# Four-layer graph neural network over a dense edge-count matrix

A Trainium2 kernel in raw Bass, and a series of changes to it. Each change is traced through the code, then its result is given.

The kernel first builds edge counts for 98 groups of 32 destination nodes in PSUM; ScalarE copies each group into fp32 and bf16 staging buffers and SP stores them to DRAM, two buffers in turn over 49 passes. Later phases (attention, gated, convolution, mean) stream count rows from DRAM, and the last three multiply them on PE against `hn` split into three bf16 parts in `G`. ScalarE and VectorE empty the PSUM banks, and GpSimd computes the powers of -0.5 for the norms. Most SBUF views are word ranges of one `arena` that phases reuse. Each phase is its own `nc.Block()`, and inside it counted semaphores order the engines, with `link` making an engine wait for its own last instruction.

## The inputs

The reference program's inputs, by name, type and shape:

~~~text
x: float32 [3125, 128]
src: int32 [103125]
dst: int32 [103125]
edge_type_9: int32 [103125]
L0_gnn_W: float32 [128, 128]
L0_gnn_a_src: float32 [4, 32]
L0_gnn_a_dst: float32 [4, 32]
L0_gnn_bias: float32 [128]
L0_gnn_gamma: float32 [128]
L0_gnn_beta: float32 [128]
L1_gnn_W_msg: float32 [128, 128]
L1_gnn_b_msg: float32 [128]
L1_gnn_edge_embed: float32 [9, 128]
L1_gnn_W_ih: float32 [384, 128]
L1_gnn_W_hh: float32 [384, 128]
L1_gnn_b_ih: float32 [384]
L1_gnn_b_hh: float32 [384]
L2_gnn_W_mlp: float32 [128, 128]
L2_gnn_b_mlp: float32 [128]
L2_gnn_gamma1: float32 [128]
L2_gnn_beta1: float32 [128]
L2_gnn_W_conv: float32 [128, 128]
L2_gnn_b_conv: float32 [128]
L2_gnn_gamma2: float32 [128]
L2_gnn_beta2: float32 [128]
L3_gnn_W1: float32 [128, 128]
L3_gnn_b1: float32 [128]
L3_gnn_W2: float32 [128, 128]
L3_gnn_b2: float32 [128]
L3_gnn_W3: float32 [128, 128]
L3_gnn_b3: float32 [128]
~~~

## The kernel

This version passes the check below. Parts that the changes do not touch are left out, as marked.

~~~python
import numpy as np
import concourse.bass as bass
from concourse import mybir
from contextlib import ExitStack
F32 = mybir.dt.float32
BF16 = mybir.dt.bfloat16
I32 = mybir.dt.int32
I16 = mybir.dt.int16
ALU = mybir.AluOpType
ACT = mybir.ActivationFunctionType
AX = mybir.AxisListType
P = 128
N, D, E = 3125, 128, 103125
H, C = 4, 32
NTYPE = 9
ET = 125
NE = E // ET
EP, EJ = 75, 11
Q = 4
R = 784
S = Q * R
GD = P // Q
NG = S // GD
U = 3
PADE = 4
NT = 25
SP_ = NT * P
TAIL = N - (NT - 1) * P
STAIL = S - (NT - 1) * P
CW = 512
NC7 = 7
CHUNKS = [(c * CW, min(CW, S - c * CW)) for c in range(NC7)]
TG = 5
EPS = 1e-5
BIG = 1e30
TINY = 2.0 ** -60
SLOPE = 0.2
BF16_MAX_COUNT = 256.0
NEG_HUGE = -3.0e38
def gnn_program(nc, t, out, dbg):
    ctx = ExitStack()
    with ctx:
        def sb(name, shape, dt):
            return ctx.enter_context(nc.sbuf_tensor(name, shape, dt))
        def sem(name):
            return ctx.enter_context(nc.semaphore(name))
        scratch = "ExternalOutput" if dbg else "Internal"
        def dram(name, shape, dt):
            return nc.dram_tensor(name, shape, dt, kind=scratch).ap()
        count32 = dram("count32", (NG * P, R), F32)
        count16 = dram("count16", (NG * P, R), BF16)
        turned16 = dram("turned16", (S, S), BF16)
        bounds_d = dram("bounds_d", (2, NE), F32)
        win_d = dram("win_d", (NG, 2), I32)
        types_d = dram("types_d", (NTYPE, S), F32)
        hn_d = dram("hn_d", (SP_, D), F32)
        rows32 = count32.rearrange("(d q) r -> d (q r)", q=Q)
        rows16 = count16.rearrange("(d q) r -> d (q r)", q=Q)
        AW = 38400
        arena = sb("arena", [P, AW], F32)
        def ar(a, shape, dt=F32, parts=P, pb=0):
            n = int(np.prod(shape)) * mybir.dt.size(dt)
            assert n % 4 == 0 and a + n // 4 <= AW, (a, shape)
            v = arena[pb:pb + parts, a:a + n // 4]
            if dt != F32:
                v = v.bitcast(dt)
            if len(shape) == 2:
                v = v.rearrange("p (a b) -> p a b", b=shape[1])
            if len(shape) == 3:
                v = v.rearrange("p (a b c) -> p a b c", b=shape[1], c=shape[2])
            return v
# ... lines 72 to 77 left out
        typ = ar(25472, [NE + PADE], F32, ET)
        Y = ar(26304, [NE + PADE + 1, NTYPE + 1], BF16, ET)
        A = [ar(30460 + 64 * i, [P], BF16, ET) for i in range(U)]
        B = [ar(30656 + 392 * i, [R], BF16, ET) for i in range(U)]
        stage32 = [ar(31840 + 784 * i, [R]) for i in range(2)]
        stage16 = [ar(33408 + 392 * i, [R], BF16) for i in range(2)]
        ovf_junk = [ar(34592 + 392 * i, [R], BF16) for i in range(2)]
        tb = ar(0, [2, NE + 1], F32, NG)
        cov = ar(1700, [NE + 1], F32, NG)
        iota_t = ar(2600, [NE + 1], F32, NG)
        iota_i = ar(3500, [NE + 1], I32, NG)
        iota128 = ar(4400, [P], I16, ET)
        iota_g = ar(4500, [P], I16, ET)
# ... lines 91 to 96 left out
        L = ar(19200, [SP_])
# ... lines 98 to 109 left out
        G = ar(15872, [NT, 3, D], BF16)
        FA, FB, FC = ar(20672, [SP_]), ar(23872, [SP_]), ar(27072, [SP_])
# ... lines 112 to 114 left out
        DB = ar(0, [SP_])
        TT = ar(35200, [SP_], F32, NTYPE)
# ... lines 117 to 120 left out
        PT = [sb(f"PT{i}", [P, TG * P], F32) for i in range(2)]
# ... lines 122 to 128 left out
        WT = sb("WT", [P, 12, D], F32)
        WW = sb("WW", [P, D + 2 * H], F32)
# ... lines 131 to 160 left out
        ps = ctx.enter_context(nc.psum_tensor("ps", [P, 8, CW], F32))
# ... lines 162 to 165 left out
        def link(eng, which, ins):
            chain[which] += 1
            ins.then_inc(s_chain[which], 1)
            eng.wait_ge(s_chain[which], chain[which])
        NPASS = NG // 2
        def halves(x):
            return x.rearrange("p (h n) -> p h n", h=2)
        def phase_counts():
# ... lines 174 to 181 left out
            with nc.Block() as block:
                @block.sync
                def _(sp):
                    for k, n in enumerate(("src", "dst", "edge_type_9")):
                        sp.dma_start(e_int[:, k, :], t[n].rearrange("(p e) -> p e", p=EP)).then_inc(edges_in, 16)
                    sp.wait_ge(bounds_ready, 1)
                    sp.dma_start(bounds_d.rearrange("k (p j) -> p k j", p=EP), tlo[:, :, :]).then_inc(bounds_st, 16)
                    sp.wait_ge(bounds_st, 16)
                    sp.dma_start(tb[:, :, 0:NE], bounds_d.partition_broadcast(NG)).then_inc(bounds_in, 16)
                    sp.wait_ge(win_ready, 1)
                    sp.dma_start(win_d, win_i[:, :]).then_inc(win_st, 16)
                    sp.wait_ge(win_st, 16)
                    sp.dma_start(wins[0:1, :], win_d.rearrange("(o g) k -> o (g k)", o=1)).then_inc(win_in, 16)
                    with sp.Fori(0, NPASS) as m:
                        for b in range(2):
                            rows = bass.ds((m * 2 + b) * P, P)
                            sp.wait_ge(staged[b], m + 2)
                            for dst, st in ((count32, stage32), (count16, stage16)):
                                sp.dma_start(dst[rows, :], st[b]).then_inc(stored[b], 16)
                    for b in range(2):
                        sp.wait_ge(stored[b], 32 * (NPASS + 1))
                @block.gpsimd
                def _(pool):
                    link(pool, "pool", gp.memset(ones[:, :], 1.0))
                    gp.affine_select(out=ident[:, :], in_=ones[:, :], compare_op=ALU.is_equal, fill=0.0, base=0,
                                     pattern=[[-1, P]], channel_multiplier=1)
                    gp.memset(onesb[:, :], 1.0)
                    gp.iota(iota_i[:, 0:NE], [[1, NE]], base=0, channel_multiplier=0)
                    gp.iota(grp_i[:, :], [[1, 1]], base=0, channel_multiplier=GD)
                    gp.iota(it9i[:, :], [[1, NTYPE]], base=0, channel_multiplier=0)
                    gp.iota(iota_g, [[1, P]], base=-P, channel_multiplier=0)
                    gp.iota(iotaR, [[1, R]], base=0, channel_multiplier=0).then_inc(consts, 1)
                @block.tensor
                def _(pe):
# ... lines 216 to 244 left out
                    with pe.Fori(0, NPASS) as m:
                        for b in range(2):
# ... lines 247 to 251 left out
                            turn(hi - U, b, False, True)
                            pt.matmul(ps[0:1, 7, 0:1], onesb[:, 0:1], onesb[:, 0:1], start=True, stop=True).then_inc(group_done[b], 1)
                @block.scalar
                def _(act):
                    for b in range(2):
                        act.sem_inc(staged[b], 1)
                        act.sem_inc(stored[b], 32)
                    with act.Fori(0, NPASS) as m:
                        for b in range(2):
                            act.wait_ge(group_done[b], m + 1)
                            act.wait_ge(stored[b], m * 32 + 32)
                            counts = ps[:, 3 * b:3 * b + 2, 0:R // 2]
                            a.activation(halves(stage32[b]), counts, ACT.Copy)
                            a.activation(halves(stage16[b]), counts, ACT.Copy)
                            a.activation(halves(ovf_junk[b]), counts, ACT.Relu, bias=neg1[:, 0:1],
                                         accum_out=ovf[:, bass.ds(m * 2 + b, 1)])
                            a.activation(Traw[:, bass.ds(m * 2 + b, 1), :].rearrange("p o k -> p (o k)"), ps[:, 3 * b + 2, 0:NTYPE],
                                         ACT.Copy).then_inc(staged[b], 1)
                @block.vector
                def _(dve):
                    dve.wait_ge(edges_in, 48)
# ... lines 273 to 276 left out
                    for k in (2, 3):
                        link(dve, "dve", v.tensor_scalar(e_key, e_f[:, 0, :], float(k * R), None, ALU.is_ge))
                        link(dve, "dve", v.tensor_tensor(e_t, e_t, e_key, ALU.add))
                    link(dve, "dve", v.scalar_tensor_tensor(e_f[:, 0, :], e_t, -float(R), e_f[:, 0, :], ALU.mult, ALU.add))
                    link(dve, "dve", v.scalar_tensor_tensor(e_key, e_f[:, 1, :], float(Q), e_t, ALU.mult, ALU.add))
                    v.tensor_scalar(e_f[:, 2, :], e_f[:, 2, :], 0.0, float(NTYPE - 1), ALU.max, ALU.min).then_inc(split_ready, 1)
                    v.memset(neg1[:, 0:1], -BF16_MAX_COUNT)
                    v.memset(tiny[:, :], TINY)
                    v.memset(key[:, NE:], -1.0)
                    v.memset(rem[:, NE:], 0.0)
                    v.memset(typ[:, NE:], 0.0)
                    k = 0
                    for dst in (key, rem, typ):
# ... lines 290 to 326 left out
                    with dve.Fori(0, NG) as g:
# ... lines 328 to 332 left out
                        with dve.Fori(lo, hi, U) as tt:
# ... lines 334 to 339 left out
                            dve.reg_add(turn_reg, turn_reg, 1)
        def layer_stats(dve, y, root_in, root_out, n):
            for k in range(NT):
                v.bn_stats(bn6[:, k, :], y[:, k, :])
# ... lines 344 to 346 left out
            link(dve, "dve", last)
            v.tensor_scalar(rstd[:, :], mv[:, :, 1], EPS, None, ALU.add).then_inc(root_in, 1)
            dve.wait_ge(root_out, n)
        def over_features(ap):
            return ap.unsqueeze(2).to_broadcast([P, NT, D])
        def norm_relu(dve):
# ... lines 353 to 368 left out
        def phase_nodes():
# ... lines 370 to 396 left out
            with nc.Block() as block:
                @block.sync
                def _(sp):
                    nonlocal n_w
                    k = 0
                    for name, n in wsrc:
                        sp.dma_start(Wraw[:, k:k + n, :], t[name].rearrange("(w p) d -> p w d", p=P)).then_inc(w_in, 16)
                        k += n
                    load_x(sp, zeroed, x_in)
                    sp.dma_start(WT[:, 10, :], t["L2_gnn_W_mlp"]).then_inc(w_in, 16)
                    sp.dma_start(WT[:, 11, :], t["L2_gnn_W_conv"]).then_inc(w_in, 16)
                    sp.dma_start(WW[:, 0:D], t["L0_gnn_W"]).then_inc(w_in, 16)
                    n_w = len(wsrc) + 3
                    for k, name in enumerate(("L0_gnn_a_src", "L0_gnn_a_dst")):
                        sp.dma_start(vec[:, 6 + k, :], t[name].rearrange("h c -> (h c)").partition_broadcast(P)).then_inc(w_in, 16)
                    for k, name in enumerate(("L0_gnn_bias", "L0_gnn_gamma", "L0_gnn_beta", "L3_gnn_b1", "L3_gnn_b2", "L3_gnn_b3")):
                        sp.dma_start(vec[:, k, :], t[name].partition_broadcast(P)).then_inc(w_in, 16)
                    for name, c0, n in cols:
                        sp.dma_start(col[:, c0:c0 + n], t[name].rearrange("(k p) -> p k", p=P), allow_slow_non_contiguous=True).then_inc(w_in, 16)
                    sp.dma_start(embx[:, :], t["L1_gnn_edge_embed"]).then_inc(w_in, 16)
                    sp.dma_start(bmsg9[:, :], t["L1_gnn_b_msg"].partition_broadcast(NTYPE)).then_inc(w_in, 16)
                    n_w += 8 + len(cols) + 2
                    taken(sp, outs, 49)
                    sp.dma_start(types_d.rearrange("k (g d) -> g k d", d=GD), T98).then_inc(t98_st, 16)
                    sp.wait_ge(t98_st, 16)
                @block.gpsimd
                def _(pool):
                    gp.memset(x[:, NT - 1, :], 0.0).then_inc(zeroed, 1)
                    link(pool, "pool", gp.memset(mhalf[:, :], -0.5))
                    pool.wait_ge(var_ready, 1)
                    gp.tensor_tensor(rstd[:, :], rstd[:, :], mhalf[:, :], ALU.pow).then_inc(std_done, 1)
                @block.vector
                def _(dve):
                    v.tensor_reduce(qsum[:, :], ident[:, :].rearrange("p (d q) -> p d q", q=Q), AX.X, ALU.add).then_inc(tq_ready, 1)
                    v.tensor_reduce(masks[:, 0:3], ident[:, :].rearrange("p (a k) -> p k a", k=32)[:, 0:3, :], AX.X, ALU.add)
                    dve.wait_ge(w_in, 16 * n_w)
                    v.tensor_tensor(embx[:, :], embx[:, :], bmsg9[:, :], ALU.add)
                    for k in range(2):
                        link(dve, "dve", v.tensor_tensor(wa_t[:, :], WW[:, 0:D], vec[:, 6 + k, :], ALU.mult))
                        last = v.tensor_reduce(WW[:, D + H * k:D + H * k + H], wa_t[:, :].rearrange("p (h c) -> p h c", h=H), AX.X, ALU.add)
                        link(dve, "dve", last)
                    v.tensor_copy(WAb, WW[:, D:D + H].unsqueeze(2).to_broadcast([P, H, P])).then_inc(ww_ready, 1)
                    dve.wait_ge(x_in, 32)
                    layer_stats(dve, x, var_ready, std_done, 1)
# ... lines 441 to 459 left out
                def _(act):
                    take_all(act, 0, made, outs, jobs[0:10])
                    act.wait_ge(x_in, 32)
                    act.wait_ge(hn_ready, 1)
                    take_all(act, 0, made, outs, jobs[10:], 10)
# ... lines 465 to 511 left out
        def phase_attention():
# ... lines 513 to 523 left out
            with nc.Block() as block:
                @block.sync
                def _(sp):
                    sp.wait_ge(cleared, 1)
                    sp.dma_start(Cb[0][:, 0:S], rows32[0:P, :]).then_inc(block_in[0], 16)
                    sp.dma_start(Cb[1][:, 0:S], rows32[P:2 * P, :]).then_inc(block_in[1], 16)
                    with sp.Fori(0, NT // 2 - 1) as m:
                        for i in range(2):
                            b = m * 2 + 2 + i
                            sp.wait_ge(logs_ready, m * 2 + 1 + i)
                            sp.dma_start(Cb[i][:, 0:S], rows32[bass.ds(b * P, P), :]).then_inc(block_in[i], 16)
                    sp.wait_ge(cleared, 2)
                    sp.dma_start(Cb[0][0:STAIL, 0:S], rows32[(NT - 1) * P:S, :]).then_inc(block_in[0], 16)
# ... lines 537 to 608 left out
                def _(act):
# ... lines 610 to 635 left out
                    def take_sums(b, i):
                        act.wait_ge(used, b * 20 + 22)
                        a.activation(aggS[i][:, :], ps[0:C + 1, 4 + i, :], ACT.Copy).then_inc(sums_out, 1)
                    def put_back(b, i):
                        act.wait_ge(back, b + 1)
                        a.activation(nb[:, bass.ds(b, 1), :].rearrange("p o n -> p (o n)"), ps[:, 6, 0:H * (C + 1)], ACT.Copy).then_inc(sums_in, 1)
                    logs(0, 0, 0)
                    relu(0, 0)
# ... lines 644 to 652 left out
                def _(pe):
# ... lines 654 to 677 left out
                    def turn_back(b, i):
# ... lines 679 to 681 left out
                        for h in range(H):
                            last = pt.transpose(ps[:, 6, h * (C + 1):(h + 1) * (C + 1)], aggS[i][:, h * P:(h + 1) * P],
                                                ident[0:C + 1, 0:C + 1])
                        last.then_inc(back, 1)
                    def body(b, i, turn, first=False):
                        for h in range(H):
                            for g in range(5):
# ... lines 689 to 691 left out
                                elif not first:
                                    weigh(b - 1, 1 - i, 3, 4)
                            pt.matmul(ps[0:1, 7, 0:1], onesb[:, 0:1], onesb[:, 0:1], start=True, stop=True, skip_group_check=True).then_inc(turned, 1)
                            if h == 2 and not first:
                                turn_back(b - 1, 1 - i)
# ... lines 697 to 702 left out
        def each(n, w=CW):
            return [(c, c * w, min(w, n - c * w)) for c in range(-(-n // w))]
        def bc_vec(k, n=NT):
            return vec[:, k:k + 1, :].to_broadcast([P, n, D])
        def split(dve):
            link(dve, "dve", v.tensor_copy(G[:, :, 0, :], hn))
            link(dve, "dve", v.tensor_tensor(rest, hn, G[:, :, 0, :], ALU.subtract))
            link(dve, "dve", v.tensor_copy(G[:, :, 1, :], rest))
            v.tensor_tensor(G[:, :, 2, :], rest, G[:, :, 1, :], ALU.subtract).then_inc(split_done, 1)
        USES = [7, 6, 6, 6]
        def stream_counts(sp, k, rows):
            def load(t_, i, m, n_rows=P):
                use = m + k * USES[i]
                if not (k == 0 and isinstance(m, int) and m == 0):
                    sp.wait_ge(ring_used[i], use)
                sp.dma_start(ring[i][0:n_rows, :], rows[bass.ds(t_ * P, n_rows), :]).then_inc(ring_in[i], 16)
            for i in range(4):
                load(i, i, 0)
            with sp.Fori(1, 6) as m:
                for i in range(4):
                    load(m * 4 + i, i, m)
            load(NT - 1, 0, 6, STAIL)
        def sum_edges(pe, k, self_loops=False):
            def tile(t_, i, m, first=False, last=False):
                rows = STAIL if last else P
                use = m + k * USES[i]
# ... lines 729 to 743 left out
                ins.then_inc(ring_used[i], 1)
            pe.wait_ge(split_done, k + 1)
            for i in range(4):
                tile(i, i, 0, first=i == 0)
# ... lines 748 to 751 left out
        def summed(eng, k):
            eng.wait_ge(ring_used[0], 7 * (k + 1))
        def phase_turn():
# ... lines 755 to 757 left out
            BANKS = [(0, 7), (7, 13), (13, 19), (19, 25)]
            def bank16(i, g, n, w):
                return ps[:, 4 * i + g, :].bitcast(BF16)[:, 0:n * P].rearrange("p (t d) -> p t d", d=P)[:, :, 0:w]
            with nc.Block() as block:
                @block.sync
                def _(sp):
                    load_x(sp, zeroed, x_in)
                    sp.dma_start(TT[:, 0:S], types_d).then_inc(tt_in, 16)
                    def store(pair, j, w=2 * P):
                        cols_ = bass.ds(pair * 2 * P, w)
                        sp.dma_start(turned16[0:(NT - 1) * P, cols_].rearrange("(t p) d -> p t d", p=P), stageT[j][:, 0:NT - 1, 0:w]).then_inc(stored[j], 16)
                        sp.dma_start(turned16[(NT - 1) * P:S, cols_], stageT[j][0:STAIL, NT - 1, 0:w]).then_inc(stored[j], 16)
                    with sp.Fori(0, 6) as q:
                        for j in range(2):
                            sp.wait_ge(took, q * 16 + 8 * j + 16)
                            store(q * 2 + j, j)
                    sp.wait_ge(took, 108)
                    store(12, 0, STAIL)
                    sp.wait_ge(stored[0], 32 * 8)
                    sp.wait_ge(stored[1], 32 * 7)
                @block.gpsimd
                def _(pool):
                    gp.memset(x[:, NT - 1, :], 0.0).then_inc(zeroed, 1)
                    for i in range(2):
                        gp.memset(stg16[i][:, S:SP_], 0.0)
                    gp.memset(TT[:, S:SP_], 0.0).then_inc(tail, 1)
                    def load(b, i, n=P):
                        pool.dma_start(stg16[i][0:n, 0:S], rows16[bass.ds(b * P, n), :]).then_inc(staged[i], 16)
                    load(0, 0)
                    load(1, 1)
                    with pool.Fori(1, 12) as m:
                        for i in range(2):
                            pool.wait_ge(turned, m * 8 - 4 + 4 * i)
                            load(m * 2 + i, i)
                    pool.wait_ge(turned, 92)
                    load(NT - 1, 0, STAIL)
                    for k in range(2):
                        pool.wait_ge(root_in, k + 1)
                        gp.tensor_tensor(rstd[:, :], rstd[:, :], mhalf[:, :], ALU.pow).then_inc(root_out, 1)
                    pool.wait_ge(root_in, 3)
                    gp.tensor_tensor(dinv[:, :], dinv[:, :], mhalf[:, :], ALU.pow).then_inc(root_out, 1)
                @block.tensor
                def _(pe):
                    pe.wait_ge(tail, 1)
                    def turn(b, i, turn_, n=P):
                        pe.wait_ge(staged[i], turn_ * 16 + 16)
                        for g, (t0, t1) in enumerate(BANKS):
                            pe.wait_ge(took, b * 4 + g + 1)
                            o = bank16(i, g, t1 - t0, n)
                            for k in range(t0, t1):
                                last = pt.transpose(o[:, k - t0, :], stg16[i][0:n, k * P:(k + 1) * P], identb[0:n, 0:n])
                            last.then_inc(turned, 1)
                    with pe.Fori(0, 12) as m:
                        turn(m * 2, 0, m)
                        turn(m * 2 + 1, 1, m)
                    turn(NT - 1, 0, 12, STAIL)
                    pe.wait_ge(took, 108)
                    for k in range(NT):
                        pt.matmul(ps[:, 0, k:k + 1], acc[:, k * P:(k + 1) * P], ones[:, 0:1], start=True, stop=True)
                    pe.wait_ge(tt_in, 16)
                    for k in range(NT):
                        last = pt.matmul(ps[:, 1, k:k + 1], TT[:, k * P:(k + 1) * P], ones[0:NTYPE, 0:1], start=True, stop=True)
                    last.then_inc(deg_made, 1)
                @block.scalar
                def _(act):
                    act.sem_inc(took, 8)
                    act.sem_inc(stored[0], 32)
                    act.sem_inc(stored[1], 32)
                    def take(b, i, j, q, w=P):
                        act.wait_ge(stored[j], q * 32 + 32)
                        for g, (t0, t1) in enumerate(BANKS):
                            act.wait_ge(turned, b * 4 + g + 1)
                            a.activation(stageT[j][:, t0:t1, i * P:i * P + w], bank16(i, g, t1 - t0, w), ACT.Copy).then_inc(took, 1)
                    with act.Fori(0, 6) as q:
                        for j in range(2):
                            for i in range(2):
                                take(q * 4 + 2 * j + i, i, j, q)
                    take(NT - 1, 0, 0, 6, STAIL)
                @block.vector
                def _(dve):
# ... lines 838 to 854 left out
                    dve.wait_ge(deg_made, 1)
                    link(dve, "dve", v.tensor_scalar(rdeg[:, :], ps[:, 0, 0:NT], 1.0, None, ALU.max))
                    link(dve, "dve", v.reciprocal(rdeg[:, :], rdeg[:, :]))
                    v.tensor_scalar(dinv[:, :], ps[:, 1, 0:NT], 1.0, None, ALU.add).then_inc(root_in, 1)
                    dve.wait_ge(root_out, 3)
        def phase_gated():
            names = ("h_by_f", "h_out", "sum_out_act", "sum_out_dve", "msg", "msg_out", "gates", "rz", "pre", "cand", "new", "back", "added", "root_in", "root_out", "zero", "deg", "deg_out", "diag")
            (h_by_f, h_out, sum_act, sum_dve, msg, msg_out, gates, rz, pre, cand, new, back, added, root_in, root_out, zero, deg, deg_out, diag_ready) = (sem("g_" + n) for n in names)
            with nc.Block() as block:
                @block.sync
                def _(sp):
                    stream_counts(sp, 0, turned16)
                @block.gpsimd
                def _(pool):
                    pool.wait_ge(deg, 7)
                    gp.memset(FB[:, S:SP_], 0.0).then_inc(zero, 1)
                    pool.wait_ge(root_in, 1)
                    gp.tensor_tensor(rstd[:, :], rstd[:, :], mhalf[:, :], ALU.pow).then_inc(root_out, 1)
                @block.tensor
                def _(pe):
                    for c, c0, cw in each(SP_):
                        for k in range(cw // P):
                            last = pt.transpose(ps[:, c, k * P:(k + 1) * P], hn[:, 4 * c + k, :], ident[:, :])
                        last.then_inc(h_by_f, 1)
                    pe.wait_ge(diag_ready, 1)
                    for c, c0, cw in each(SP_):
                        pe.wait_ge(h_out, c + 1)
                        pt.matmul(ps[:, c, 0:cw], ones[:, :], FB[:, c0:c0 + cw], start=True, stop=True).then_inc(deg, 1)
                    pe.wait_ge(deg_out, 7)
                    sum_edges(pe, 0)
                    pe.wait_ge(sum_act, 4)
                    pe.wait_ge(sum_dve, 3)
                    for c, c0, cw in each(S):
                        pt.matmul(ps[:, c, 0:cw], WT[:, 0, :], FB[:, c0:c0 + cw], start=True, stop=False)
                        pt.matmul(ps[:, c, 0:cw], embx[:, :], TT[:, c0:c0 + cw], start=False, stop=True).then_inc(msg, 1)
                    pe.wait_ge(msg_out, 7)
                    def gate(c, c0, cw):
                        if c >= 2:
                            pe.wait_ge(added, c - 1)
                        b0 = 4 * (c % 2)
                        m_, h_ = FC[:, c0:c0 + cw], FA[:, c0:c0 + cw]
                        for k in range(2):
                            pt.matmul(ps[:, b0 + k, 0:cw], WT[:, 1 + k, :], m_, start=True, stop=False)
                            pt.matmul(ps[:, b0 + k, 0:cw], WT[:, 4 + k, :], h_, start=False, stop=True)
                        pt.matmul(ps[:, b0 + 2, 0:cw], WT[:, 3, :], m_, start=True, stop=True)
                        pt.matmul(ps[:, b0 + 3, 0:cw], WT[:, 6, :], h_, start=True, stop=True).then_inc(gates, 1)
                    def by_node(c, c0, cw):
                        pe.wait_ge(new, c + 1)
                        for k in range(-(-cw // P)):
                            last = pt.transpose(ps[:, 4 * (c % 2), k * P:(k + 1) * P], FB[:, c0 + k * P:c0 + (k + 1) * P], ident[:, :])
                        last.then_inc(back, 1)
                    pe.wait_ge(zero, 1)
                    for c, c0, cw in each(S):
                        gate(c, c0, cw)
                        if c:
                            by_node(*each(S)[c - 1])
                    by_node(*each(S)[6])
                @block.scalar
                def _(act):
                    for c, c0, cw in each(SP_):
                        act.wait_ge(h_by_f, c + 1)
                        a.activation(FA[:, c0:c0 + cw], ps[:, c, 0:cw], ACT.Copy).then_inc(h_out, 1)
                    for c, c0, cw in each(SP_):
                        act.wait_ge(deg, c + 1)
                        a.activation(DB[:, c0:c0 + cw], ps[:, c, 0:cw], ACT.Copy).then_inc(deg_out, 1)
                    summed(act, 0)
                    for c, c0, cw in each(S)[0::2]:
                        a.activation(FB[:, c0:c0 + cw], ps[:, c, 0:cw], ACT.Copy).then_inc(sum_act, 1)
                    for c, c0, cw in each(S):
                        act.wait_ge(msg, c + 1)
                        a.activation(FC[:, c0:c0 + cw], ps[:, c, 0:cw], ACT.Copy).then_inc(msg_out, 1)
                    for c, c0, cw in each(S):
                        act.wait_ge(gates, c + 1)
                        if c:
                            act.wait_ge(new, c)
                        b0 = 4 * (c % 2)
                        a.activation(gr[:, 0:cw], ps[:, b0, 0:cw], ACT.Sigmoid, bias=col[:, 12:13])
                        a.activation(gz[:, 0:cw], ps[:, b0 + 1, 0:cw], ACT.Sigmoid, bias=col[:, 13:14]).then_inc(rz, 1)
                        act.wait_ge(pre, c + 1)
                        a.activation(gn[:, 0:cw], gn[:, 0:cw], ACT.Tanh, bias=col[:, 2:3]).then_inc(cand, 1)
                @block.vector
                def _(dve):
                    link(dve, "dve", v.tensor_tensor(col[:, 12:14], col[:, 0:2], col[:, 3:5], ALU.add))
                    v.tensor_tensor(FB.rearrange("p (t d) -> p t d", d=P), ident[:, :].unsqueeze(1).to_broadcast([P, NT, P]),
                                    dinv[:, :].unsqueeze(2).to_broadcast([P, NT, P]), ALU.mult).then_inc(diag_ready, 1)
                    split(dve)
                    summed(dve, 0)
                    for c, c0, cw in each(S)[1::2]:
                        v.tensor_copy(FB[:, c0:c0 + cw], ps[:, c, 0:cw]).then_inc(sum_dve, 1)
                    for c, c0, cw in each(S):
                        b0 = 4 * (c % 2)
                        dve.wait_ge(rz, c + 1)
                        link(dve, "dve", v.scalar_tensor_tensor(gn[:, 0:cw], ps[:, b0 + 3, 0:cw], col[:, 5:6], gr[:, 0:cw], ALU.add, ALU.mult))
                        v.tensor_tensor(gn[:, 0:cw], gn[:, 0:cw], ps[:, b0 + 2, 0:cw], ALU.add).then_inc(pre, 1)
                        dve.wait_ge(cand, c + 1)
                        link(dve, "dve", v.tensor_tensor(gr[:, 0:cw], FA[:, c0:c0 + cw], gn[:, 0:cw], ALU.subtract))
                        link(dve, "dve", v.tensor_tensor(gr[:, 0:cw], gr[:, 0:cw], gz[:, 0:cw], ALU.mult))
                        v.tensor_tensor(FB[:, c0:c0 + cw], gr[:, 0:cw], gn[:, 0:cw], ALU.add).then_inc(new, 1)
                        dve.wait_ge(back, c + 1)
                        xs = x[:, 4 * c:4 * c + -(-cw // P), :].rearrange("p t d -> p (t d)")
                        n_ = -(-cw // P) * P
                        v.tensor_tensor(xs, xs, ps[:, b0, 0:n_], ALU.add).then_inc(added, 1)
                    dve.wait_ge(added, 7)
                    layer_stats(dve, x, root_in, root_out, 1)
                    norm_relu(dve)
        def phase_conv():
            names = ("h_by_f", "h_out", "mlp", "mlp_out", "bn_in", "bn_out", "normed", "conv", "scaled", "sum_out", "biased", "back", "added", "root_in", "root_out", "shifted")
            (h_by_f, h_out, mlp, mlp_out, bn_in, bn_out, normed, conv, scaled, sum_out, biased, back, added, root_in, root_out, shifted) = (sem("c_" + n) for n in names)
            def batch_norm(dve, n, g, b):
# ... lines 964 to 970 left out
                link(dve, "dve", v.tensor_tensor(col[:, 19:20], col[:, 20:21], mv[:, 0, 0:1], ALU.mult))
                v.tensor_tensor(col[:, 21:22], col[:, b:b + 1], col[:, 19:20], ALU.subtract).then_inc(shifted, 1)
            with nc.Block() as block:
                @block.sync
                def _(sp):
                    stream_counts(sp, 1, turned16)
                @block.gpsimd
                def _(pool):
                    for k in range(2):
                        pool.wait_ge(bn_in, k + 1)
                        gp.tensor_tensor(col[:, 18:19], col[:, 18:19], mhalf[:, 0:1], ALU.pow).then_inc(bn_out, 1)
                    pool.wait_ge(root_in, 1)
                    gp.tensor_tensor(rstd[:, :], rstd[:, :], mhalf[:, :], ALU.pow).then_inc(root_out, 1)
                @block.tensor
                def _(pe):
                    for c, c0, cw in each(SP_):
                        for k in range(cw // P):
                            last = pt.transpose(ps[:, c, k * P:(k + 1) * P], hn[:, 4 * c + k, :], ident[:, :])
                        last.then_inc(h_by_f, 1)
                    for c, c0, cw in each(SP_):
                        pe.wait_ge(h_out, c + 1)
                        pt.matmul(ps[:, c, 0:cw], WT[:, 10, :], FA[:, c0:c0 + cw], start=True, stop=True).then_inc(mlp, 1)
                    pe.wait_ge(normed, 1)
                    for c, c0, cw in each(SP_):
                        for k in range(cw // P):
                            last = pt.matmul(ps[:, c, k * P:(k + 1) * P], FA[:, c0 + k * P:c0 + (k + 1) * P], WT[:, 11, :], start=True, stop=True)
                        last.then_inc(conv, 1)
                    pe.wait_ge(scaled, 7)
                    sum_edges(pe, 1, self_loops=True)
                    pe.wait_ge(normed, 2)
                    for c, c0, cw in each(SP_):
                        for k in range(cw // P):
                            last = pt.transpose(ps[:, c, k * P:(k + 1) * P], FA[:, c0 + k * P:c0 + (k + 1) * P], ident[:, :])
                        last.then_inc(back, 1)
                @block.scalar
                def _(act):
                    for c, c0, cw in each(SP_):
                        act.wait_ge(h_by_f, c + 1)
                        a.activation(FA[:, c0:c0 + cw], ps[:, c, 0:cw], ACT.Copy).then_inc(h_out, 1)
                    for c, c0, cw in each(SP_):
                        act.wait_ge(mlp, c + 1)
                        a.activation(FB[:, c0:c0 + cw], ps[:, c, 0:cw], ACT.Identity, bias=col[:, 6:7]).then_inc(mlp_out, 1)
                    act.wait_ge(mlp_out, 7)
                    act.wait_ge(shifted, 1)
                    a.activation(FA, FB, ACT.Relu, scale=col[:, 20:21], bias=col[:, 21:22]).then_inc(normed, 1)
                    act.wait_ge(sum_out, 7)
                    a.activation(FB, FB, ACT.Identity, bias=col[:, 9:10]).then_inc(biased, 1)
                    act.wait_ge(biased, 1)
                    act.wait_ge(shifted, 2)
                    a.activation(FA, FB, ACT.Relu, scale=col[:, 20:21], bias=col[:, 21:22]).then_inc(normed, 1)
                @block.vector
                def _(dve):
                    dve.wait_ge(mlp_out, 7)
                    batch_norm(dve, 1, 7, 8)
                    for c, c0, cw in each(SP_):
                        k0, n_ = 4 * c, cw // P
                        dve.wait_ge(conv, c + 1)
                        v.tensor_tensor(hn[:, k0:k0 + n_, :], ps[:, c, 0:cw].rearrange("p (t d) -> p t d", d=D),
                                        dinv[:, k0:k0 + n_].unsqueeze(2).to_broadcast([P, n_, D]), ALU.mult).then_inc(scaled, 1)
                    dve.wait_ge(scaled, 7)
                    split(dve)
                    summed(dve, 1)
                    for c, c0, cw in each(S):
                        v.tensor_tensor(FB[:, c0:c0 + cw], ps[:, c, 0:cw], DB[:, c0:c0 + cw], ALU.mult).then_inc(sum_out, 1)
                    dve.wait_ge(biased, 1)
                    batch_norm(dve, 2, 10, 11)
                    for c, c0, cw in each(SP_):
                        dve.wait_ge(back, c + 1)
                        xs = x[:, 4 * c:4 * c + cw // P, :].rearrange("p t d -> p (t d)")
                        v.tensor_tensor(xs, xs, ps[:, c, 0:cw], ALU.add).then_inc(added, 1)
                    dve.wait_ge(added, 7)
                    layer_stats(dve, x, root_in, root_out, 1)
                    norm_relu(dve)
        def phase_mean():
            names = ("h_by_f", "h_out", "lin", "lin_out", "sum_out_act", "sum_out_dve", "out_ready", "out_st")
            h_by_f, h_out, lin, lin_out, sum_act, sum_dve, out_ready, out_st = (sem("m_" + n) for n in names)
            with nc.Block() as block:
                @block.sync
                def _(sp):
                    stream_counts(sp, 2, rows16)
                    stream_counts(sp, 3, rows16)
                    sp.wait_ge(out_ready, 1)
                    sp.dma_start(out[0:(NT - 1) * P, :].rearrange("(t p) d -> p t d", p=P), hn[:, 0:NT - 1, :]).then_inc(out_st, 16)
                    sp.dma_start(out[(NT - 1) * P:N, :], hn[0:TAIL, NT - 1, :]).then_inc(out_st, 16)
                    sp.wait_ge(out_st, 32)
                @block.tensor
                def _(pe):
                    for c, c0, cw in each(SP_):
                        for k in range(cw // P):
                            last = pt.transpose(ps[:, c, k * P:(k + 1) * P], hn[:, 4 * c + k, :], ident[:, :])
                        last.then_inc(h_by_f, 1)
                    def linear(src, w):
                        for c, c0, cw in each(SP_):
                            for k in range(cw // P):
                                last = pt.matmul(ps[:, c, k * P:(k + 1) * P], src[:, c0 + k * P:c0 + (k + 1) * P], WT[:, w, :], start=True, stop=True)
                            last.then_inc(lin, 1)
                    pe.wait_ge(h_out, 7)
                    linear(FA, 7)
                    for k in range(2):
                        pe.wait_ge(lin_out, 7 * (k + 1))
                        sum_edges(pe, 2 + k)
                        pe.wait_ge(sum_act, 4 * (k + 1))
                        pe.wait_ge(sum_dve, 3 * (k + 1))
                        linear(FB, 8 + k)
                @block.scalar
                def _(act):
                    for c, c0, cw in each(SP_):
                        act.wait_ge(h_by_f, c + 1)
                        a.activation(FA[:, c0:c0 + cw], ps[:, c, 0:cw], ACT.Copy).then_inc(h_out, 1)
                    for k in range(2):
                        summed(act, 2 + k)
                        for c, c0, cw in each(S)[0::2]:
                            a.activation(FB[:, c0:c0 + cw], ps[:, c, 0:cw], ACT.Relu).then_inc(sum_act, 1)
                @block.vector
                def _(dve):
                    for k in range(3):
                        for c, c0, cw in each(SP_):
                            k0, n_ = 4 * c, cw // P
                            o, src = hn[:, k0:k0 + n_, :], ps[:, c, 0:cw].rearrange("p (t d) -> p t d", d=D)
                            dve.wait_ge(lin, 7 * k + c + 1)
                            if k == 0:
                                v.tensor_tensor(o, src, bc_vec(3, n_), ALU.add).then_inc(lin_out, 1)
                            else:
                                v.tensor_tensor(o, src, rdeg[:, k0:k0 + n_].unsqueeze(2).to_broadcast([P, n_, D]), ALU.mult).then_inc(lin_out, 1)
                        dve.wait_ge(lin_out, 7 * (k + 1))
                        if k:
                            link(dve, "dve", v.tensor_tensor(hn, hn, bc_vec(3 + k), ALU.add))
                        if k == 2:
                            v.tensor_tensor(hn, hn, x, ALU.add).then_inc(out_ready, 1)
                            break
                        split(dve)
                        summed(dve, 2 + k)
                        for c, c0, cw in each(S)[1::2]:
                            v.tensor_scalar(FB[:, c0:c0 + cw], ps[:, c, 0:cw], 0.0, None, ALU.max).then_inc(sum_dve, 1)
        acc_done, shift_step, shifted = sem("a_acc_done"), sem("a_shift_step"), sem("a_shifted")
        split_done = sem("split_done")
# ... lines 1107 to 1114 left out
        phase_conv()
        phase_mean()
_IN = ["x", "src", "dst", "edge_type_9", "L0_gnn_W", "L0_gnn_a_src", "L0_gnn_a_dst", "L0_gnn_bias", "L0_gnn_gamma", "L0_gnn_beta",
       "L1_gnn_W_msg", "L1_gnn_b_msg", "L1_gnn_edge_embed", "L1_gnn_W_ih", "L1_gnn_W_hh", "L1_gnn_b_ih", "L1_gnn_b_hh",
       "L2_gnn_W_mlp", "L2_gnn_b_mlp", "L2_gnn_gamma1", "L2_gnn_beta1", "L2_gnn_W_conv", "L2_gnn_b_conv", "L2_gnn_gamma2", "L2_gnn_beta2",
       "L3_gnn_W1", "L3_gnn_b1", "L3_gnn_W2", "L3_gnn_b2", "L3_gnn_W3", "L3_gnn_b3"]
DBG = False
def kernel(**inputs):
    import concourse.bacc as _bacc
    from concourse.bass_utils import run_bass_kernel_spmd as _run
    nc = _bacc.Bacc("TRN2", target_bir_lowering=False, num_devices=1)
    arrays, aps = {}, {}
    for name in _IN:
        a = np.ascontiguousarray(inputs[name])
        arrays[f"in_{name}"] = a
        aps[name] = nc.dram_tensor(f"in_{name}", a.shape, mybir.dt.from_np(a.dtype), kind="ExternalInput").ap()
    out = nc.dram_tensor("out_x", (N, D), F32, kind="ExternalOutput").ap()
# ... lines 1132 to 1135 left out
~~~

## The check

Each version is built for the chip and then run in the instruction-level simulator with its race detector on. The run must end, and the outputs must be finite and agree with the reference within bounds. A version can fail by a data race (a PSUM bank conflict among them), a semaphore race, a deadlock, NaN or inf, wrong values, a read of memory that it has not written, or a refusal by the build. The simulator fills memory that was never written with NaN and refuses most reads of bytes that still belong to an earlier tile.

## Change 1, to the kernel above

~~~diff
--- before.py
+++ after.py
@@ -4,6 +4,7 @@
 from contextlib import ExitStack
 F32 = mybir.dt.float32
 BF16 = mybir.dt.bfloat16
+FP8 = mybir.dt.float8e4
 I32 = mybir.dt.int32
 I16 = mybir.dt.int16
 ALU = mybir.AluOpType
@@ -35,7 +36,7 @@
 BIG = 1e30
 TINY = 2.0 ** -60
 SLOPE = 0.2
-BF16_MAX_COUNT = 256.0
+FP8_MAX_COUNT = 16.0
 NEG_HUGE = -3.0e38
 def gnn_program(nc, t, out, dbg):
     ctx = ExitStack()
@@ -47,8 +48,13 @@
         scratch = "ExternalOutput" if dbg else "Internal"
         def dram(name, shape, dt):
             return nc.dram_tensor(name, shape, dt, kind=scratch).ap()
+        dumps = []
+        def dump(name, ap):
+            if dbg:
+                dumps.append((nc.dram_tensor("d_" + name, ap.shape, ap.dtype, kind="ExternalOutput").ap(), ap))
         count32 = dram("count32", (NG * P, R), F32)
         count16 = dram("count16", (NG * P, R), BF16)
+        count8 = dram("count8", (NG * P, R // 4), I32)
         turned16 = dram("turned16", (S, S), BF16)
         bounds_d = dram("bounds_d", (2, NE), F32)
         win_d = dram("win_d", (NG, 2), I32)
@@ -81,6 +87,8 @@
         B = [ar(30656 + 392 * i, [R], BF16, ET) for i in range(U)]
         stage32 = [ar(31840 + 784 * i, [R]) for i in range(2)]
         stage16 = [ar(33408 + 392 * i, [R], BF16) for i in range(2)]
+        stage8 = [ar(34192 + 196 * i, [R], FP8) for i in range(2)]
+        stage8w = [ar(34192 + 196 * i, [R // 4], I32) for i in range(2)]
         ovf_junk = [ar(34592 + 392 * i, [R], BF16) for i in range(2)]
         tb = ar(0, [2, NE + 1], F32, NG)
         cov = ar(1700, [NE + 1], F32, NG)
@@ -196,10 +204,10 @@
                         for b in range(2):
                             rows = bass.ds((m * 2 + b) * P, P)
                             sp.wait_ge(staged[b], m + 2)
-                            for dst, st in ((count32, stage32), (count16, stage16)):
+                            for dst, st in ((count32, stage32), (count16, stage16), (count8, stage8w)):
                                 sp.dma_start(dst[rows, :], st[b]).then_inc(stored[b], 16)
                     for b in range(2):
-                        sp.wait_ge(stored[b], 32 * (NPASS + 1))
+                        sp.wait_ge(stored[b], 48 * (NPASS + 1))
                 @block.gpsimd
                 def _(pool):
                     link(pool, "pool", gp.memset(ones[:, :], 1.0))
@@ -255,14 +263,15 @@
                 def _(act):
                     for b in range(2):
                         act.sem_inc(staged[b], 1)
-                        act.sem_inc(stored[b], 32)
+                        act.sem_inc(stored[b], 48)
                     with act.Fori(0, NPASS) as m:
                         for b in range(2):
                             act.wait_ge(group_done[b], m + 1)
-                            act.wait_ge(stored[b], m * 32 + 32)
+                            act.wait_ge(stored[b], m * 48 + 48)
                             counts = ps[:, 3 * b:3 * b + 2, 0:R // 2]
                             a.activation(halves(stage32[b]), counts, ACT.Copy)
                             a.activation(halves(stage16[b]), counts, ACT.Copy)
+                            a.activation(halves(stage8[b]), counts, ACT.Copy, saturate=False)
                             a.activation(halves(ovf_junk[b]), counts, ACT.Relu, bias=neg1[:, 0:1],
                                          accum_out=ovf[:, bass.ds(m * 2 + b, 1)])
                             a.activation(Traw[:, bass.ds(m * 2 + b, 1), :].rearrange("p o k -> p (o k)"), ps[:, 3 * b + 2, 0:NTYPE],
@@ -280,7 +289,7 @@
                     link(dve, "dve", v.scalar_tensor_tensor(e_f[:, 0, :], e_t, -float(R), e_f[:, 0, :], ALU.mult, ALU.add))
                     link(dve, "dve", v.scalar_tensor_tensor(e_key, e_f[:, 1, :], float(Q), e_t, ALU.mult, ALU.add))
                     v.tensor_scalar(e_f[:, 2, :], e_f[:, 2, :], 0.0, float(NTYPE - 1), ALU.max, ALU.min).then_inc(split_ready, 1)
-                    v.memset(neg1[:, 0:1], -BF16_MAX_COUNT)
+                    v.memset(neg1[:, 0:1], -FP8_MAX_COUNT)
                     v.memset(tiny[:, :], TINY)
                     v.memset(key[:, NE:], -1.0)
                     v.memset(rem[:, NE:], 0.0)
~~~

The change adds FP8 tiles `stage8`, viewed as I32 in `stage8w`, stores them to `count8` as a third DMA per buffer, raises the `stored` counts to 48 and lowers the overflow bound to 16. Two things are to be checked: whether every `stored` seed and wait matches three stores per pass, and whether the arena words of `stage8` overlap no buffer live in `phase_counts`.

`act.sem_inc(stored[b], 48)` seeds each semaphore, and SP now issues three DMAs of 16 per buffer and pass, 48 in all. SP issues the stores of pass `m` only after `sp.wait_ge(staged[b], m + 2)`, and `staged[b]` stands at m + 1 until ScalarE's last activation of that pass. So at `act.wait_ge(stored[b], m * 48 + 48)` the count can hold only the seed and the earlier passes, 48 + 48m, and every earlier store must be complete. At the end 48 + 49 * 48 = 2400, exactly `48 * (NPASS + 1)`. ScalarE's queue is strict FIFO, so the `staged` increment on the `Traw` activation follows the `stage8` copy.

A `stage8` tile is 784 one-byte elements, 196 words, and the pair spans words 34192 to 34584. The two `stage16` tiles run from 33408 to 34192, and `ovf_junk` starts at 34592. The new words fit the gap with 8 to spare. `stage8w` names the same words as 196 I32 elements, equal to the `R // 4` columns of `count8`, so the store needs no cast.

Verdict: it passes the check.

Result: the version passed the check.

## Change 2, on top of change 1

~~~diff
--- before.py
+++ after.py
@@ -62,6 +62,7 @@
         hn_d = dram("hn_d", (SP_, D), F32)
         rows32 = count32.rearrange("(d q) r -> d (q r)", q=Q)
         rows16 = count16.rearrange("(d q) r -> d (q r)", q=Q)
+        rows8 = count8.rearrange("(d q) r -> d (q r)", q=Q)
         AW = 38400
         arena = sb("arena", [P, AW], F32)
         def ar(a, shape, dt=F32, parts=P, pb=0):
@@ -867,16 +868,17 @@
                     v.tensor_scalar(dinv[:, :], ps[:, 1, 0:NT], 1.0, None, ALU.add).then_inc(root_in, 1)
                     dve.wait_ge(root_out, 3)
         def phase_gated():
-            names = ("h_by_f", "h_out", "sum_out_act", "sum_out_dve", "msg", "msg_out", "gates", "rz", "pre", "cand", "new", "back", "added", "root_in", "root_out", "zero", "deg", "deg_out", "diag")
-            (h_by_f, h_out, sum_act, sum_dve, msg, msg_out, gates, rz, pre, cand, new, back, added, root_in, root_out, zero, deg, deg_out, diag_ready) = (sem("g_" + n) for n in names)
+            names = ("h_by_f", "h_out", "sum_out_act", "sum_out_dve", "msg", "msg_out", "gates", "rz", "pre", "cand", "new", "back", "added", "root_in", "root_out", "zero", "deg", "deg_out")
+            (h_by_f, h_out, sum_act, sum_dve, msg, msg_out, gates, rz, pre, cand, new, back, added, root_in, root_out, zero, deg, deg_out) = (sem("g_" + n) for n in names)
             with nc.Block() as block:
                 @block.sync
                 def _(sp):
                     stream_counts(sp, 0, turned16)
                 @block.gpsimd
                 def _(pool):
-                    pool.wait_ge(deg, 7)
                     gp.memset(FB[:, S:SP_], 0.0).then_inc(zero, 1)
+                    pool.wait_ge(deg_out, 7)
+                    link(pool, "pool", gp.tensor_tensor(DB[:, 0:S], DB[:, 0:S], mhalf[:, 0:1].to_broadcast([P, S]), ALU.pow))
                     pool.wait_ge(root_in, 1)
                     gp.tensor_tensor(rstd[:, :], rstd[:, :], mhalf[:, :], ALU.pow).then_inc(root_out, 1)
                 @block.tensor
@@ -885,11 +887,7 @@
                         for k in range(cw // P):
                             last = pt.transpose(ps[:, c, k * P:(k + 1) * P], hn[:, 4 * c + k, :], ident[:, :])
                         last.then_inc(h_by_f, 1)
-                    pe.wait_ge(diag_ready, 1)
-                    for c, c0, cw in each(SP_):
-                        pe.wait_ge(h_out, c + 1)
-                        pt.matmul(ps[:, c, 0:cw], ones[:, :], FB[:, c0:c0 + cw], start=True, stop=True).then_inc(deg, 1)
-                    pe.wait_ge(deg_out, 7)
+                    pe.wait_ge(h_out, 7)
                     sum_edges(pe, 0)
                     pe.wait_ge(sum_act, 4)
                     pe.wait_ge(sum_dve, 3)
@@ -897,6 +895,9 @@
                         pt.matmul(ps[:, c, 0:cw], WT[:, 0, :], FB[:, c0:c0 + cw], start=True, stop=False)
                         pt.matmul(ps[:, c, 0:cw], embx[:, :], TT[:, c0:c0 + cw], start=False, stop=True).then_inc(msg, 1)
                     pe.wait_ge(msg_out, 7)
+                    for c, c0, cw in each(S):
+                        pt.matmul(ps[:, c, 0:cw], ones[0:NTYPE, :], TT[:, c0:c0 + cw], start=True, stop=True).then_inc(deg, 1)
+                    pe.wait_ge(deg_out, 7)
                     def gate(c, c0, cw):
                         if c >= 2:
                             pe.wait_ge(added, c - 1)
@@ -923,15 +924,15 @@
                     for c, c0, cw in each(SP_):
                         act.wait_ge(h_by_f, c + 1)
                         a.activation(FA[:, c0:c0 + cw], ps[:, c, 0:cw], ACT.Copy).then_inc(h_out, 1)
-                    for c, c0, cw in each(SP_):
-                        act.wait_ge(deg, c + 1)
-                        a.activation(DB[:, c0:c0 + cw], ps[:, c, 0:cw], ACT.Copy).then_inc(deg_out, 1)
                     summed(act, 0)
                     for c, c0, cw in each(S)[0::2]:
                         a.activation(FB[:, c0:c0 + cw], ps[:, c, 0:cw], ACT.Copy).then_inc(sum_act, 1)
                     for c, c0, cw in each(S):
                         act.wait_ge(msg, c + 1)
                         a.activation(FC[:, c0:c0 + cw], ps[:, c, 0:cw], ACT.Copy).then_inc(msg_out, 1)
+                    for c, c0, cw in each(S):
+                        act.wait_ge(deg, c + 1)
+                        a.activation(DB[:, c0:c0 + cw], ps[:, c, 0:cw], ACT.Identity, bias=ones[:, 0:1]).then_inc(deg_out, 1)
                     for c, c0, cw in each(S):
                         act.wait_ge(gates, c + 1)
                         if c:
@@ -944,8 +945,6 @@
                 @block.vector
                 def _(dve):
                     link(dve, "dve", v.tensor_tensor(col[:, 12:14], col[:, 0:2], col[:, 3:5], ALU.add))
-                    v.tensor_tensor(FB.rearrange("p (t d) -> p t d", d=P), ident[:, :].unsqueeze(1).to_broadcast([P, NT, P]),
-                                    dinv[:, :].unsqueeze(2).to_broadcast([P, NT, P]), ALU.mult).then_inc(diag_ready, 1)
                     split(dve)
                     summed(dve, 0)
                     for c, c0, cw in each(S)[1::2]:
@@ -1127,7 +1126,7 @@
        "L1_gnn_W_msg", "L1_gnn_b_msg", "L1_gnn_edge_embed", "L1_gnn_W_ih", "L1_gnn_W_hh", "L1_gnn_b_ih", "L1_gnn_b_hh",
        "L2_gnn_W_mlp", "L2_gnn_b_mlp", "L2_gnn_gamma1", "L2_gnn_beta1", "L2_gnn_W_conv", "L2_gnn_b_conv", "L2_gnn_gamma2", "L2_gnn_beta2",
        "L3_gnn_W1", "L3_gnn_b1", "L3_gnn_W2", "L3_gnn_b2", "L3_gnn_W3", "L3_gnn_b3"]
-DBG = False
+DBG = True
 def kernel(**inputs):
     import concourse.bacc as _bacc
     from concourse.bass_utils import run_bass_kernel_spmd as _run
~~~

The change builds `DB` from column sums of `TT` after the messages, with the power on GpSimd, drops the diagonal product, moves the `FB` tail memset, adds `rows8` and sets `DBG`. Two things are to be checked: whether `DB` is complete in every column `phase_conv` reads, and whether the memset of `FB[:, S:SP_]` may run at block start without a wait on `deg`.

`phase_conv` reads `DB[:, c0:c0 + cw]` over `each(S)`, columns 0 to 3135. PE's new products cover the same seven chunks: `ones[0:NTYPE, :]` against `TT` puts the sum of nine type counts on all partitions, ScalarE adds `ones[:, 0:1]`, and Pool raises `DB[:, 0:S]` to -0.5. PE writes these banks after `pe.wait_ge(msg_out, 7)` and starts the gates after seven `deg_out`. Pool also waits for those seven, and `link` holds it until the power has landed. Only then can it issue the `rstd` power that raises `root_out`, for which `layer_stats` makes VectorE wait. Every column read is final.

The diagonal write of `FB` and the product that read it are both gone. The other writes of `FB` in this block run over `each(S)` and stop at column 3135. Only `by_node` of chunk 6 reaches columns 3136 to 3199, and `pe.wait_ge(zero, 1)` precedes it. The memset meets no unordered access in its block, and the block boundary already separates phases: PE's first transposes read `hn` with no wait.

Verdict: it passes the check.

Result: the version passed the check.

## Change 3, to the kernel above

~~~diff
--- before.py
+++ after.py
@@ -255,7 +255,7 @@
                 def _(act):
                     for b in range(2):
                         act.sem_inc(staged[b], 1)
-                        act.sem_inc(stored[b], 32)
+                        act.sem_inc(stored[b], 48)
                     with act.Fori(0, NPASS) as m:
                         for b in range(2):
                             act.wait_ge(group_done[b], m + 1)
~~~

The change raises ScalarE's initial increment of `stored[b]` from 32 to 48 and leaves the waits and the two stores per pass as they are. Two things are to be checked: whether ScalarE's wait for `m * 32 + 32` proves that both earlier stores have read `stage32[b]` and `stage16[b]`, and whether SP's wait for `32 * (NPASS + 1)` covers the final stores.

`stored[b]` starts at 48, and each pass adds two DMA increments of 16. In pass 0 the seed satisfies the wait for 32, ScalarE fills `stage32[0]` and `stage16[0]`, and SP issues both stores. In pass 1 ScalarE waits for 1 * 32 + 32 = 64. The count needs only 16 more, while the two stores bring 32, so either one alone can satisfy the wait. The DMA page of the Trainium skill states that completion is not FIFO per issuing engine and that increments of two transfers in flight mix in a shared semaphore. ScalarE may therefore overwrite a staging buffer that the other store is still reading. This wait on `stored[0]` is a semaphore race, and the hazard exists on the chip too.

After the loop SP waits for 32 * 50 = 1600, while the total comes to 48 + 49 * 32 = 1616. The surplus of 16 lets that wait pass with 16 increments still outstanding. This second fault lies behind all 49 passes, so ScalarE's wait in pass 1 is met first.

Verdict: it fails with a semaphore race.

Result: the version failed with a semaphore race.

~~~text
SemaphoreRace: Activation (I-534) waits for semaphore $137 stored0 >= 64, which can be met by SP (I-79) (incremented it to 64) and also by SP (I-82) (incremented it to 80): on hardware the wait may pass after either.
~~~

## Change 4, on top of change 2

~~~diff
--- before.py
+++ after.py
@@ -718,7 +718,8 @@
             link(dve, "dve", v.tensor_copy(G[:, :, 0, :], hn))
             link(dve, "dve", v.tensor_tensor(rest, hn, G[:, :, 0, :], ALU.subtract))
             link(dve, "dve", v.tensor_copy(G[:, :, 1, :], rest))
-            v.tensor_tensor(G[:, :, 2, :], rest, G[:, :, 1, :], ALU.subtract).then_inc(split_done, 1)
+            link(dve, "dve", v.tensor_tensor(G[:, :, 2, :], rest, G[:, :, 1, :], ALU.subtract))
+            v.memset(neg1[:, 3:4], 0.0).then_inc(split_done, 1)
         USES = [7, 6, 6, 6]
         def stream_counts(sp, k, rows):
             def load(t_, i, m, n_rows=P):
@@ -790,6 +791,7 @@
                     gp.memset(x[:, NT - 1, :], 0.0).then_inc(zeroed, 1)
                     for i in range(2):
                         gp.memset(stg16[i][:, S:SP_], 0.0)
+                    gp.memset(mhalf[:, :], -0.5)
                     gp.memset(TT[:, S:SP_], 0.0).then_inc(tail, 1)
                     def load(b, i, n=P):
                         pool.dma_start(stg16[i][0:n, 0:S], rows16[bass.ds(b * P, n), :]).then_inc(staged[i], 16)
@@ -878,7 +880,7 @@
                 def _(pool):
                     gp.memset(FB[:, S:SP_], 0.0).then_inc(zero, 1)
                     pool.wait_ge(deg_out, 7)
-                    link(pool, "pool", gp.tensor_tensor(DB[:, 0:S], DB[:, 0:S], mhalf[:, 0:1].to_broadcast([P, S]), ALU.pow))
+                    gp.tensor_tensor(DB[:, 0:S], DB[:, 0:S], mhalf[:, 0:1].to_broadcast([P, S]), ALU.pow)
                     pool.wait_ge(root_in, 1)
                     gp.tensor_tensor(rstd[:, :], rstd[:, :], mhalf[:, :], ALU.pow).then_inc(root_out, 1)
                 @block.tensor
~~~

The change links the last subtraction in `split` and signals `split_done` from a memset of `neg1[:, 3:4]`, sets `mhalf` again in `phase_turn`, and unlinks the power on `DB`. Two things are to be checked: whether the new `mhalf` memset is ordered before the `phase_turn` powers that read it, and whether the unlinked `DB` write has landed before `phase_conv` reads it.

Pool issues the `mhalf` memset directly before the `TT` memset that raises `tail`. PE opens with `pe.wait_ge(tail, 1)` and adds to `turned` only after it. Pool's load loop waits for `turned` at 1 * 8 - 4 = 4 before its first trip's load, and the three powers stand after that loop. By the GPSIMD page of the Trainium skill an instruction completes only when all eight cores are done, and each core takes its instructions in order. `tail` therefore covers the `mhalf` memset, and `turned` carries that back to Pool before any power reads it.

In `phase_gated` Pool issues the `DB` power, waits for `root_in`, and issues the `rstd` power that raises `root_out`. By the same per-core order, `root_out` shows that the `DB` power has finished as well. `layer_stats` ends with `dve.wait_ge(root_out, n)`, and VectorE multiplies by `DB` only later, in `phase_conv`. In `split` the `link` waits for the third part of `G` before the `neg1` memset, so `split_done` still rises once per call with `G` complete.

Verdict: it passes the check.

Result: the version passed the check.

## Change 5, on top of change 2

~~~diff
--- before.py
+++ after.py
@@ -432,7 +432,7 @@
                 @block.gpsimd
                 def _(pool):
                     gp.memset(x[:, NT - 1, :], 0.0).then_inc(zeroed, 1)
-                    link(pool, "pool", gp.memset(mhalf[:, :], -0.5))
+                    gp.memset(mhalf[:, :], -0.5)
                     pool.wait_ge(var_ready, 1)
                     gp.tensor_tensor(rstd[:, :], rstd[:, :], mhalf[:, :], ALU.pow).then_inc(std_done, 1)
                 @block.vector
@@ -718,7 +718,8 @@
             link(dve, "dve", v.tensor_copy(G[:, :, 0, :], hn))
             link(dve, "dve", v.tensor_tensor(rest, hn, G[:, :, 0, :], ALU.subtract))
             link(dve, "dve", v.tensor_copy(G[:, :, 1, :], rest))
-            v.tensor_tensor(G[:, :, 2, :], rest, G[:, :, 1, :], ALU.subtract).then_inc(split_done, 1)
+            link(dve, "dve", v.tensor_tensor(G[:, :, 2, :], rest, G[:, :, 1, :], ALU.subtract))
+            v.memset(neg1[:, 3:4], 0.0).then_inc(split_done, 1)
         USES = [7, 6, 6, 6]
         def stream_counts(sp, k, rows):
             def load(t_, i, m, n_rows=P):
@@ -790,6 +791,7 @@
                     gp.memset(x[:, NT - 1, :], 0.0).then_inc(zeroed, 1)
                     for i in range(2):
                         gp.memset(stg16[i][:, S:SP_], 0.0)
+                    gp.memset(mhalf[:, :], -0.5)
                     gp.memset(TT[:, S:SP_], 0.0).then_inc(tail, 1)
                     def load(b, i, n=P):
                         pool.dma_start(stg16[i][0:n, 0:S], rows16[bass.ds(b * P, n), :]).then_inc(staged[i], 16)
@@ -878,7 +880,7 @@
                 def _(pool):
                     gp.memset(FB[:, S:SP_], 0.0).then_inc(zero, 1)
                     pool.wait_ge(deg_out, 7)
-                    link(pool, "pool", gp.tensor_tensor(DB[:, 0:S], DB[:, 0:S], mhalf[:, 0:1].to_broadcast([P, S]), ALU.pow))
+                    gp.tensor_tensor(DB[:, 0:S], DB[:, 0:S], mhalf[:, 0:1].to_broadcast([P, S]), ALU.pow)
                     pool.wait_ge(root_in, 1)
                     gp.tensor_tensor(rstd[:, :], rstd[:, :], mhalf[:, :], ALU.pow).then_inc(root_out, 1)
                 @block.tensor
~~~

The change unlinks the `mhalf` memset in `phase_nodes` and the `DB` power, sets `mhalf` again in `phase_turn`, and signals `split_done` from a `neg1` memset after a linked subtraction. Two things are to be checked: whether the wait on `var_ready` orders the `phase_nodes` memset of `mhalf` before the power on `rstd`, and whether the `phase_turn` memset is ordered before its readers.

Pool's body in `phase_nodes` carries two increments: `zeroed` on the memset of `x` and `std_done` on the power. The `mhalf` memset lies between them with neither an increment nor a `link`. `var_ready` is raised by VectorE's add into `rstd` in `layer_stats`, which runs behind `dve.wait_ge(x_in, 32)`, and `load_x` takes `zeroed`. What that wait can tell about Pool stops at the `x` memset, one instruction short of the `mhalf` memset. The power on `rstd` reads `mhalf` with nothing that shows the write complete, which is a data race on `mhalf`. The GPSIMD page of the Trainium skill describes stale reads where a different core wrote the partitions. Here each core reads back its own sixteen, so the rule of the race detector is broken, not that chip rule.

The `phase_turn` memset precedes the `TT` memset that raises `tail`; PE waits for `tail` before adding to `turned`, and Pool waits for `turned` before its powers. That place is ordered, but it runs in a later block, after the unordered read has already happened.

Verdict: it fails with a data race.

Result: the version failed with a data race.

~~~text
RaceCondition: Single-core race (core 0)
READ(mhalf) without proper synchronization with prior op WRITE(mhalf) which is Pool instruction #15, but this READ is only synchronized with Pool instructions through #14.
Prior Instruction I-818 :  PL Memset out=[dt.float32@mhalf_set:[[25, 128], [1, 25]]] mode=Const constant=3204448256 
Current Instruction I-820 :  PL TensorTensor wait:S[n_var]>=1 out=[dt.float32@rstd_set:[[25, 128], [1, 25]]] in=[dt.float32@rstd_set:[[25, 128], [1, 25]], dt.float32@mhalf_set:[[25, 128], [1, 25]]] op=AluOpType.pow  update:S[n_std]++1
~~~
